# A change to a kernel

A Trainium2 kernel in raw Bass. Each change is traced through the code before it is run; then its result is given, and at the end why.

## The inputs

From the reference program:

~~~python
kernel_name = 'mk_adj_ffn_d1_adj_r2_523c96'
~~~

The reference program's inputs, by name, type and shape:

~~~text
x: float32 [4096, 512]
adj: float32 [4096, 4096]
L0_gnn_key: float32 [4096, 512]
L0_gnn_value: float32 [4096, 512]
L0_gnn_Wq: float32 [512, 512]
L0_gnn_bq: float32 [512]
L0_gnn_Wk: float32 [512, 512]
L0_gnn_bk: float32 [512]
L0_gnn_Wv: float32 [512, 512]
L0_gnn_bv: float32 [512]
L0_gnn_Wm: float32 [512, 512]
L0_gnn_bm: float32 [512]
L0_ffn_Wg: float32 [512, 8]
L0_ffn_bg: float32 [8]
L0_ffn_We: float32 [8, 512, 512]
L0_ffn_be: float32 [8, 512]
~~~

## The kernel

This version passes the check below. Parts that the changes do not touch are left out, as marked.

~~~python
from contextlib import ExitStack
import concourse.bass as bass
from concourse import mybir
F32 = mybir.dt.float32
F16 = mybir.dt.float16
U32 = mybir.dt.uint32
ALU = mybir.AluOpType
ACT = mybir.ActivationFunctionType
AX_X = mybir.AxisListType.X
P = 128
NEG = -1e9
THRESHOLD = 1e-5
EPS = 1e-5
WS = 16.0
def graph_attention_moe_kernel(nc, x, adj, keyT, valueT, Wq, bq, Wk, bk, Wv, bv, WmT, bm, Wg, bg, WeT, be, outs):
    N, D = x.shape
    E = WeT.shape[0]
    KC = D // P
    T = N // P
    GT = D // P
# ... lines 21 to 23 left out
    C = N // CW
    MT = CW // P
    HALVES = len(outs)
    TH = T // HALVES
    NH = N // HALVES
    REGION = TH + 1
    DUMMY = E * REGION
# ... lines 31 to 35 left out
    TOKS = 16
    ROW = D + 2
    RING = 16
    YB = 4
    BEHIND = 3
# ... lines 41 to 43 left out
    TABLE_STEPS = 25
    assert TOKS % RING == 0 and len(OF_HALF) == SEQ and LEAD + PAIRS == BLOCKS and (T % HALVES) == 0
    PIECES = 4
    WP = D // 2
    assert E * 2 == TH and E == C and CW == D
# ... lines 49 to 55 stand in the diff
            return ctx.enter_context(nc.sbuf_tensor(name, shape, dt))
        def sem(name):
            return ctx.enter_context(nc.semaphore(name))
        key_region = sb("key_region", [P, 2 * KC * N], F16)
        val_region = sb("val_region", [P, 2 * T * D], F16)
        work = sb("work", [P, WORK], F32)
# ... lines 62 to 65 left out
        raw = val_region[:, 0:8 * KC * D].bitcast(F32).rearrange("p (w k d) -> p w k d", w=4, k=KC)
        wq_raw, wk_raw, wv_raw, wmT_raw = (raw[:, i] for i in range(4))
        w_split = val_region[:, 8 * KC * D:16 * KC * D].rearrange("p (w h k d) -> p w h k d", w=4, h=2, k=KC)
        wq, wk, wv, wmT = (w_split[:, i] for i in range(4))
        taken = [0]
        def carve(words):
            at = taken[0]
            taken[0] += words
            assert taken[0] <= WORK, taken
            return work[:, at:at + words]
        foldA = carve(KC * D).bitcast(F16).rearrange("p (h k d) -> p h k d", h=2, k=KC)
        foldV = carve(KC * D).bitcast(F16).rearrange("p (h k d) -> p h k d", h=2, k=KC)
        key_in = carve(KC * GW).rearrange("p (k n) -> p k n", k=KC)
        val_in = carve(KC * GW).rearrange("p (k n) -> p k n", k=KC)
        x_in = carve(GT * D).rearrange("p (t d) -> p t d", t=GT)
        vT = carve(KC * GW).bitcast(F16).rearrange("p (h k n) -> p h k n", h=2, k=KC)
        xnT = carve(KC * GW).bitcast(F16).rearrange("p (h k n) -> p h k n", h=2, k=KC)
        r_junk = carve(D)
        q_out = carve(KC * GW).bitcast(F16).rearrange("p (t h k n) -> p t h k n", t=GT, h=2, k=KC)
        g_row = carve(D)
# ... lines 86 to 89 left out
        taken[0] = 0
        w = carve(N)
        p_split = carve(N).bitcast(F16).rearrange("p (c h n) -> p c (h n)", c=C, h=2)
        adj_in = carve(ADJ * CW).rearrange("p (c n) -> p c n", c=ADJ)
        pT = carve(PTR * MT * P).bitcast(F16).rearrange("p (b f n) -> p b f n", b=PTR, f=2 * MT)
        s_adj = carve(2 * CW).rearrange("p (b n) -> p b n", b=2)
        prob = carve(2 * CW).rearrange("p (b n) -> p b n", b=2)
        q_in = carve(KC * P).bitcast(F16).rearrange("p (h k n) -> p h k n", h=2, k=KC)
        row_split = carve(D).bitcast(F16)
        row_hi_part, row_lo_part = row_split[:, 0:D], row_split[:, D:2 * D]
        ynT = carve(KC * P).bitcast(F16).rearrange("p (f n) -> p f n", f=2 * KC)
# ... lines 101 to 109 stand in the diff
        k_real = q1_words[0:1, BLOCKS * E:BLOCKS * E + BLOCKS]
        is_spare = q1_words[0:1, BLOCKS * E + BLOCKS:BLOCKS * E + 2 * BLOCKS]
        later = q1_words[:, 0:P]
        passed = q1_words[:, P:P + 2 * E].rearrange("p (i e) -> p i e", i=2)
        assert BLOCKS * (E + 2) <= KC * P
        taken[0] = 0
        be_all = carve(E * D).rearrange("p (e d) -> p e d", e=E)
        tokT = carve(YB * KC * P).bitcast(F16).rearrange("p (b h k n) -> p b h k n", b=YB, h=2, k=KC)
        y_tmp = carve(2 * D).rearrange("p (b d) -> p b d", b=2)
        assert taken[0] <= 12288
        moe_words = val_region[:, :].bitcast(F32)
        y_out = moe_words[:, 0:RING * D].rearrange("p (b d) -> p b d", b=RING)
        tok_in = [work[:, at:at + ROW] for at in range(12288, 12288 + YB * ROW, ROW)]
        tok_in += [moe_words[:, at:at + ROW] for at in range(RING * D, RING * D + (TOKS - YB) * ROW, ROW)]
        row_last = moe_words[:, RING * D + (TOKS - YB) * ROW:RING * D + (TOKS - YB + 1) * ROW]
        assert len(tok_in) == TOKS and 12288 + YB * ROW <= 14848
        ident = sb("ident", [P, P], F32)
        ones = sb("ones", [P, P], F32)
        neg_half = sb("neg_half", [P, GT], F32)
        c_row = sb("c_row", [P, D], F32)
# ... lines 130 to 142 left out
        moments = sb("moments", [P, GT, 2], F32)
        var_eps = sb("var_eps", [P, GT], F32)
        rstd = sb("rstd", [P, GT], F32)
# ... lines 146 to 164 left out
        picked = sb("picked", [P, E], F16)
        tri = sb("tri", [P, P], F32)
        tri_half = sb("tri_half", [P, P], F16)
        ones_half = sb("ones_half", [P, P], F16)
        row_ids = sb("row_ids", [P, TH], F32)
# ... lines 170 to 176 stand in the diff
        slots_u = sb("slots_u", [P, 2], U32)
        gate_last = sb("gate_last", [P, 2], F32)
        slots_last = sb("slots_last", [P, 2], U32)
        blocks_u = sb("blocks_u", [P, E], U32)
        blocks_f = [sb(f"blocks_f{i}", [P, E + E // 2], F32) for i in range(2)]
# ... lines 182 to 209 left out
        slots = [nc.dram_tensor(f"slots{h}", ((DUMMY + 1) * P, ROW), F32, kind="Internal").ap() for h in range(HALVES)]
# ... lines 211 to 270 left out
        exp_done = sem("exp_done")
        p_hi = sem("p_hi")
# ... lines 273 to 285 left out
        we_loaded = [sem(f"we_loaded{e}") for e in range(E)]
# ... lines 287 to 293 left out
        row_hi = sem("row_hi")
# ... lines 295 to 299 left out
        gate_mm = sem("gate_mm")
        gate_step = sem("gate_step")
        egap_done = sem("egap_done")
        pick_step = sem("pick_step")
        rank_mm = sem("rank_mm")
        slot_step = sem("slot_step")
        gate_put = sem("gate_put")
        slotted = sem("slotted")
        tables_step = sem("tables_step")
        slots_reset = sem("slots_reset")
        tables_done = sem("tables_done")
        overlaps_done = sem("overlaps_done")
        padded = [sem(f"padded{h}") for h in range(HALVES)]
        tok_loaded = [sem(f"tok_loaded{b}") for b in range(TOKS)]
        tok_meta = sem("tok_meta")
        tokT_mm = sem("tokT_mm")
        tokT_hi = sem("tokT_hi")
        tokT_lo = sem("tokT_lo")
        y_mm = sem("y_mm")
# ... lines 319 to 324 stand in the diff
            def __init__(self, first):
                self.first, self.h = first, OF_HALF[first]
                self.at = OF_HALF[:first].count(self.h) + self.h * BLOCKS
                self.b2, self.bank, self.b8, self.b16 = first % 2, first % YB, first % RING, first % TOKS
            def count(self, back=0):
                return self.first - back + 1
            def uses(self, n, back=0):
                return (self.first - back) // n + 1
            def added(self, back):
                return self.uses(RING, back) * 16 + PRIMED
            def has(self, back):
                return self.first >= back
            def beside(self, back):
                return self.has(back) and OF_HALF[self.first - back] == self.h
# ... lines 339 to 344 left out
        def _(sp):
# ... lines 346 to 349 left out
            with nc.allow_non_contiguous_dma(reason="small bias columns"):
# ... lines 351 to 353 left out
                sp.dma_start(bg_all[:, :], bg.rearrange("(a e) -> a e", a=1).to_broadcast([P, E])).then_inc(b_loaded, 16)
            sp.dma_start(bm_row, bm.rearrange("(a d) -> a d", a=1)).then_inc(b_loaded, 16)
            def load_group(g):
                sp.dma_start(val_in, valueT_v[:, :, bass.ds(g * GW, GW)]).then_inc(val_loaded, 16)
                sp.dma_start(x_in, x_groups[:, bass.ds(g * GT, GT), :]).then_inc(x_loaded, 16)
                sp.dma_start(key_in, keyT_v[:, :, bass.ds(g * GW, GW)]).then_inc(key_loaded, 16)
            load_group(0)
            with sp.Fori(0, G - 1) as g:
                sp.wait_ge(val_lo, g + 1)
                sp.dma_start(val_in, valueT_v[:, :, bass.ds(g * GW + GW, GW)]).then_inc(val_loaded, 16)
                sp.wait_ge(xnT_mm, g * GT + GT)
                sp.wait_ge(r_done, g * GT + GT)
                sp.dma_start(x_in, x_groups[:, bass.ds(g * GT + GT, GT), :]).then_inc(x_loaded, 16)
                sp.wait_ge(key_lo, g + 1)
                sp.dma_start(key_in, keyT_v[:, :, bass.ds(g * GW + GW, GW)]).then_inc(key_loaded, 16)
                sp.wait_ge(proj_lo, g * 8 + 8)
                sp.dma_start(q_dram[bass.ds(g * GT, GT)].rearrange("t p f -> p t f"),
# ... lines 371 to 385 left out
            def residual_io(t, h):
# ... lines 387 to 389 left out
                sp.dma_start(out_tiles[h][t - h * TH], x1_out).then_inc(x1_stored, 16)
# ... lines 391 to 394 left out
            def turn_probs(t, c):
                sp.wait_ge(p_lo, t * C + c + 1)
                settle()
                if not (is0(t) and c < PTR):
# ... lines 399 to 405 left out
            def attend_io(t, h=None, last=False):
                turn_probs(t - 1, 0)
                turn_probs(t - 1, 1)
                adjacency(t, 4)
                adjacency(t, 5)
                turn_probs(t - 1, 2)
                adjacency(t, 6)
                turn_probs(t - 1, 3)
                if h is not None:
                    residual_io(t - 2, h)
                adjacency(t, 7)
                for c in range(ADJ, C):
                    turn_probs(t - 1, c)
                    if not last and c < C - 1:
                        adjacency(t + 1, c - ADJ)
                    if c == 4 and h is not None:
                        turn_rows(t - 2)
                if not last:
                    sp.wait_ge(s_mm, t * C + C)
                    settle()
                    sp.dma_start(q_in, q_dram[t + 1]).then_inc(q_loaded, 16)
                    adjacency(t + 1, C - 1 - ADJ)
            def pad_regions(h):
                sp.wait_ge(tables_done, h + 1)
                for e in range(E):
                    at = sp.value_load(pad_at[0:1, h, e:e + 1], min_val=0, max_val=(DUMMY - 1) * P)
                    sp.dma_start(slots[h][bass.ds(at, P), :], pad_row[:, :]).then_inc(padded[h], 16)
            for c in range(ADJ, C):
                adjacency(0, c)
            for c in range(ADJ):
                adjacency(1, c)
            attend_io(1)
# ... lines 438 to 453 stand in the diff
                    sp.wait_ge(tokT_mm, st.count(TOKS))
                    sp.wait_ge(tok_meta, st.count(TOKS))
                at = sp.value_load(tab_row[0:1, bass.ds(st.at, 1)], min_val=0, max_val=DUMMY * P)
                sp.dma_start(tok_in[st.b16], slots[st.h][bass.ds(at, P), :]).then_inc(tok_loaded[st.b16], 16)
            def expert_ready(e):
                sp.wait_ge(we_loaded[e], 48)
                sp.sem_inc(we_ready, 1)
            sp.wait_ge(padded[0], 16 * E)
            for b in range(RING):
                sp.wait_ge(y_added[b], PRIMED)
            sp.wait_ge(slotted, 32 * TH)
# ... lines 465 to 467 left out
            sp.wait_ge(tables_done, 1)
# ... lines 469 to 475 left out
            sp.dma_start(out_tiles[1][TH - 1], x1_out).then_inc(x1_stored, 16)
# ... lines 477 to 494 left out
                load_block(st)
            expert_ready(6)
            load_block(lead[23])
            expert_ready(7)
            for st in lead[24:]:
                load_block(st)
            pad_regions(1)
            sp.wait_ge(slotted, 32 * T)
            sp.wait_ge(padded[1], 16 * E)
            for st in rest:
                load_block(st)
            for b in range(RING):
                sp.wait_ge(y_added[b], 16 * len(range(b, SEQ, RING)) + PRIMED)
        @block.gpsimd
        def _(pool):
# ... lines 510 to 518 left out
            nc.gpsimd.memset(tri[:, :], 1.0).then_inc(ident_step, 1)
            nc.gpsimd.memset(pad_row[:, :], 0.0).then_inc(ident_step, 1)
            pool.wait_ge(ident_step, 4)
            nc.gpsimd.affine_select(out=tri[:, :], in_=tri[:, :], compare_op=ALU.is_gt, fill=0.0, base=0,
                                    pattern=[[1, P]], channel_multiplier=-1).then_inc(pads_ready, 1)
            for dst, step, n, base, per_row in ((pad_row[:, D:D + 1], 0, 1, NH, 1), (block_no[:, :], -2, 2, 0, 1), (row_ids[:, :], P, TH, 0, 1),
# ... lines 525 to 528 left out
            for h in range(HALVES):
                for q in range(4):
                    rows = P // 4
                    part = slice(q * rows, (q + 1) * rows)
                    nc.gpsimd.dma_start(outs[h][NH + q * rows:NH + (q + 1) * rows, :], pad_row[part, 0:D]
                                        ).then_inc(y_added[8 * h + 2 * q], 16)
                    nc.gpsimd.dma_start(slots[h][DUMMY * P + q * rows:DUMMY * P + (q + 1) * rows, :], pad_row[part, :]
                                        ).then_inc(y_added[8 * h + 2 * q + 1], 16)
            with pool.Fori(0, G) as g:
                pool.wait_ge(var_done, g + 1)
                nc.gpsimd.tensor_tensor(rstd[:, :], var_eps[:, :], neg_half[:, :], ALU.pow).then_inc(rstd_done, 1)
            def settle():
                pool.sem_inc(wait_passed_pool, 1)
            def inverse_deviation(t):
                pool.wait_ge(yvar_done, t + 1)
                settle()
                nc.gpsimd.tensor_tensor(rstd[:, 0:1], var_eps[:, 0:1], neg_half[:, 0:1], ALU.pow).then_inc(yrstd_done, 1)
            def scatter_row(t, h, i):
                if i:
                    pool.wait_ge(slotted, t * 32 + 16)
# ... lines 549 to 555 stand in the diff
                settle()
                nc.gpsimd.indirect_dma_start(
                    out=slots[h], out_offset=bass.IndirectOffsetOnAxis(ap=where[:, i:i + 1], axis=0),
                    in_=row, in_offset=None).then_inc(slotted, 16)
            def scatter_rows(t, h):
                scatter_row(t, h, 0)
                scatter_row(t, h, 1)
            with pool.Fori(0, TH) as t:
                inverse_deviation(t)
                scatter_rows(t, 0)
            with pool.Fori(TH, T - 2) as t:
                inverse_deviation(t)
                scatter_rows(t, 1)
            inverse_deviation(T - 2)
            inverse_deviation(T - 1)
            def add_block(st):
                pool.wait_ge(y_scaled, st.count())
                settle()
# ... lines 574 to 581 stand in the diff
                        pool.wait_ge(y_added[(st.first - back) % RING], overlap + (st.added(back) - 16))
                        settle()
                nc.gpsimd.indirect_dma_start(
                    out=outs[st.h], out_offset=bass.IndirectOffsetOnAxis(ap=tok_id(st.b16), axis=0),
                    in_=y_out[:, st.b8, :], in_offset=None, compute_op=ALU.add).then_inc(y_added[st.b8], 16)
            for b in range(RING):
                pool.wait_ge(y_added[b], PRIMED)
                settle()
            pool.wait_ge(x1_stored, 16 * TH)
# ... lines 591 to 602 left out
        def _(act):
            def split_weights(pairs, loaded):
                for o in range(KC):
                    act.wait_ge(loaded[o], 32)
                    for dst, src in pairs:
                        nc.scalar.activation(dst[:, 0, o, :], src[:, o, :], ACT.Copy, scale=WS).then_inc(w_hi, 1)
            split_weights(((wq, wq_raw), (wk, wk_raw)), wqk_loaded)
            split_weights(((wv, wv_raw), (wmT, wmT_raw)), wvm_loaded)
            for i in range(2 * KC):
                act.wait_ge(fold_mm, i + 1)
                dst = (foldA if i < KC else foldV)[:, 0, i % KC, :]
                nc.scalar.activation(dst, ps[:, i, :], ACT.Copy, scale=1.0 / WS).then_inc(fold_hi, 1)
            def split_values(g):
                act.wait_ge(val_loaded, g * 16 + 16)
                if not is0(g):
                    act.wait_ge(proj_mm, g * 8 - 4)
                nc.scalar.activation(vT[:, 0], val_in, ACT.Copy).then_inc(val_hi, 1)
            def project(g, last=False):
                def turned(s):
                    act.wait_ge(xnT_mm, g * GT + s + 1)
                    if s == 0 and not is0(g):
                        act.wait_ge(proj_mm, g * 8)
                    nc.scalar.activation(xnT[:, 0, :, s * P:(s + 1) * P],
                                         tr_bank(s).rearrange("p (k n) -> p k n", k=KC), ACT.Copy).then_inc(xnT_hi, 1)
                for s in range(GT):
                    act.wait_ge(proj_mm, g * 8 + s + 1)
                    nc.scalar.activation(v[:, 0, g * GT + s, :], mm_bank(s), ACT.Copy).then_inc(proj_hi, 1)
# ... lines 630 to 633 left out
                for j in range(KC):
                    if j == (0 if last else 1):
                        act.wait_ge(key_loaded, g * 16 + 16)
                        nc.scalar.activation(kT[:, g, 0], key_in, ACT.Copy).then_inc(key_hi, 1)
                    act.wait_ge(proj_mm, g * 8 + 4 + j + 1)
                    if j == 0 and not is0(g):
# ... lines 640 to 645 left out
            with act.Fori(1, G - 1) as g:
                project(g)
            project(G - 1, last=True)
            def absolute(t, c):
                act.wait_ge(s_read, t * C + c + 1)
                if not is0(t):
                    act.wait_ge(p_hi, t * C - C + c + 1)
                nc.scalar.activation(w[:, c * CW:(c + 1) * CW], s_adj[:, c % 2, :], ACT.Abs).then_inc(abs_done, 1)
            def exponent(t, c):
                if c == 0:
                    act.wait_ge(bias_done, t + 1)
                if not (is0(t) and c < 2):
                    act.wait_ge(p_lo, t * C + c - 1)
                nc.scalar.activation(prob[:, c % 2, :], w[:, c * CW:(c + 1) * CW], ACT.Exp,
                                     bias=exp_bias[:, :], scale=1.0 / SS,
                                     accum_out=sum_part[:, c:c + 1]).then_inc(exp_done, 1)
                if not is0(t):
                    act.wait_ge(pT_loaded[c % PTR], (t - 1) * 16 * (C // PTR) + 16 * (c // PTR + 1))
                nc.scalar.activation(p_split[:, c, 0:CW], w[:, c * CW:(c + 1) * CW], ACT.Exp,
                                     bias=exp_bias[:, :], scale=1.0 / SS).then_inc(p_hi, 1)
# ... lines 666 to 677 left out
            def piece_high(i, q):
                act.wait_ge(piece_loaded, i * (PIECES * 16) + (q + 1) * 16)
                if not (is0(i) and q == 0):
                    act.wait_ge(piece_stored, i * (PIECES * 16) + q * 16)
                nc.scalar.activation(we_halves[:, 0, :], we_stage, ACT.Copy, scale=WS).then_inc(piece_hi, 1)
            def load_expert(e):
# ... lines 684 to 691 stand in the diff
                    exponent(t - 1, c)
                if stores:
                    store_piece(t - 3, 3)
                if splits:
                    load_piece(t - 2, 0)
                absolute(t, 0)
                if last:
                    load_expert(0)
                exponent(t - 1, 4)
                absolute(t, 1)
                if last:
                    load_expert(1)
                for c in range(5, C):
                    exponent(t - 1, c)
                absolute(t, 2)
                if splits:
                    piece_high(t - 2, 0)
                absolute(t, 3)
                if last:
                    load_expert(2)
                if splits:
                    store_piece(t - 2, 0)
                    load_piece(t - 2, 1)
                if routes:
                    split_rows(t - 2)
                absolute(t, 4)
                if splits:
                    piece_high(t - 2, 1)
                absolute(t, 5)
                if splits:
                    store_piece(t - 2, 1)
                    load_piece(t - 2, 2)
                absolute(t, 6)
                if splits:
                    piece_high(t - 2, 2)
                    store_piece(t - 2, 2)
                    load_piece(t - 2, 3)
                if routes and not last:
                    gap_exponent(t - 2)
                absolute(t, 7)
                if splits:
                    piece_high(t - 2, 3)
            def split_rows(t):
# ... lines 735 to 741 stand in the diff
            attend(1, False)
            attend(2, True, True)
            with act.Fori(3, TH + 2) as t:
                attend(t, True, True, True)
            attend(TH + 2, True, stores=True)
            with act.Fori(TH + 3, T - 1) as t:
                attend(t, True)
            act.wait_ge(piece_stored, 16 * PIECES * 2 * E)
            attend(T - 1, True)
            for c in range(C):
                exponent(T - 1, c)
# ... lines 753 to 760 stand in the diff
                if st.has(YB):
                    act.wait_ge(y_mm, st.count(YB))
                nc.scalar.activation(tokT[:, st.bank, 0], tokT_bank(st.b2).rearrange("p (k n) -> p k n", k=KC),
                                     ACT.Copy).then_inc(tokT_hi, 1)
            def block_gate(st):
                act.wait_ge(y_biased, st.count())
                if st.has(RING):
                    act.wait_ge(y_added[st.b8], st.added(RING))
                nc.scalar.activation(y_out[:, st.b8, :], y_tmp[:, st.b2, :], ACT.Copy,
# ... lines 770 to 773 left out
                block_hi(st)
            for st in lead:
                block_hi(st.ahead())
                block_gate(st)
                if st.first == 0:
# ... lines 779 to 786 stand in the diff
                    gap_exponent(T - 1)
            for st in rest:
                if st.first + AHEAD < SEQ:
                    block_hi(st.ahead())
                block_gate(st)
        @block.vector
        def _(dve):
            def settle():
                dve.sem_inc(wait_passed, 1)
            nc.vector.memset(ones[:, :], 1.0).then_inc(ones_ready, 1)
# ... lines 797 to 811 left out
            for wide, col in ((bk_wide, bk_col), (bv_wide, bv_col)):
                for k in range(KC):
                    nc.vector.tensor_scalar(wide[:, 0, k, :], ones[:, :], col[:, k:k + 1], None, ALU.mult)
            nc.vector.tensor_copy(bq_split[:, :, 0], bq_col[:, :]).then_inc(b_hi, 1)
            dve.wait_ge(b_hi, 1)
            for wide, col in ((bk_wide, bk_col), (bv_wide, bv_col)):
                for k in range(KC):
                    nc.vector.scalar_tensor_tensor(wide[:, 1, k, :], ones[:, :], col[:, k:k + 1], wide[:, 0, k, :],
# ... lines 820 to 846 left out
            def spread(g):
# ... lines 848 to 853 left out
                for s in range(GT):
                    last = nc.vector.bn_aggr(moments[:, s, :], stats[:, s, :])
                last.then_inc(moments_done, 1)
                dve.wait_ge(moments_done, g + 1)
                nc.vector.tensor_scalar(var_eps[:, :], moments[:, :, 1], EPS, None, ALU.add).then_inc(var_done, 1)
            def normalize(g):
                dve.wait_ge(rstd_done, g + 1)
                for s in range(GT):
                    nc.vector.tensor_scalar(x_in[:, s, :], x_in[:, s, :], moments[:, s, 0:1], rstd[:, s:s + 1],
                                            ALU.subtract, ALU.mult).then_inc(xn_done, 1)
            def project(g, last=False):
# ... lines 865 to 869 left out
                def key_bias(s):
                    dve.wait_ge(xn_done, g * GT + s + 1)
                    if not (is0(g) and s == 0):
# ... lines 873 to 886 left out
                nc.vector.tensor_copy(r_all[:, bass.ds(g * GT, GT)], r_tmp[:, :]).then_inc(r_kept, 1)
# ... lines 888 to 907 left out
            with dve.Fori(1, G - 1) as g:
# ... lines 909 to 911 left out
            def row_consts(t):
                nc.vector.tensor_copy(r_cur[:, :], r_all[:, bass.ds(t, 1)]).then_inc(rcur_done, 1)
# ... lines 914 to 933 left out
            def low_half(t, c):
                dve.wait_ge(p_hi, t * C + c + 1)
                nc.vector.tensor_tensor(p_split[:, c, CW:2 * CW], prob[:, c % 2, :], p_split[:, c, 0:CW],
                                        ALU.subtract).then_inc(p_lo, 1)
            def inverse_sum(t):
                dve.wait_ge(exp_done, t * C + C)
# ... lines 940 to 946 left out
            def residual(t):
# ... lines 948 to 950 left out
                if not is0(t):
                    dve.wait_ge(x1_stored, t * 16)
                nc.vector.scalar_tensor_tensor(x1_out, o_last if isl(t, T) else o_bank, inv_sum[:, :], x_res, ALU.mult,
# ... lines 954 to 960 left out
            def route_stats(t):
                dve.wait_ge(x1_done, t + 1)
                nc.vector.bn_stats(stats[:, 0, :], x1_out).then_inc(ystats_done, 1)
                dve.wait_ge(ystats_done, t + 1)
                settle()
                nc.vector.bn_aggr(moments[:, 0, :], stats[:, 0, :]).then_inc(ymom_done, 1)
                dve.wait_ge(ymom_done, t + 1)
# ... lines 968 to 982 stand in the diff
                def step(ins):
                    n[0] += 1
                    ins.then_inc(done, 1)
                    dve.wait_ge(done, t * per_tile + n[0])
# ... lines 987 to 998 left out
                step(nc.vector.max_index(top_idx[:, :], top8[:, :], logits[:, :]))
                step(nc.vector.tensor_copy(top_idx_f[:, :], top_idx[:, :]))
                step(nc.vector.tensor_tensor(gap[:, :], top8[:, 1:2], top8[:, 0:1], ALU.subtract))
            def route_gates(t):
# ... lines 1003 to 1008 stand in the diff
                step = stepper(pick_step, t, PICK_STEPS)
                nc.vector.tensor_scalar(pick[:, 0, :], iota_e[:, :], top_idx_f[:, 0:1], None, ALU.is_equal)
                step(nc.vector.tensor_scalar(pick[:, 1, :], iota_e[:, :], top_idx_f[:, 1:2], None, ALU.is_equal))
                step(nc.vector.tensor_tensor(picked[:, :], pick[:, 0, :], pick[:, 1, :], ALU.add))
            def route_slots(t, h):
                step = stepper(slot_step, t, SLOT_STEPS)
                dve.wait_ge(rank_mm, t + 1)
                step(nc.vector.tensor_tensor(slot_of[:, :], rank_bank, next_slot[:, :], ALU.add))
                for i in range(2):
                    step(nc.vector.tensor_tensor_reduce(out=slot_junk[:, :], in0=pick[:, i, :], in1=slot_of[:, :],
# ... lines 1019 to 1025 stand in the diff
            row0 = slice(0, 1)
            def count_blocks(h):
                step = stepper(tables_step, h, TABLE_STEPS)
                nc.vector.tensor_copy(pad_at[row0, h, :], next_slot[row0, :])
                step(nc.vector.scalar_tensor_tensor(blocks_u[:, :], next_slot[:, :], float(P - 1),
# ... lines 1031 to 1035 left out
                step(nc.vector.tensor_copy(blocks_f[0][:, Z:], blocks_u[:, :]))
                nc.vector.tensor_scalar(region_gap[:, :], blocks_f[0][:, Z:], -1.0, float(REGION), ALU.mult, ALU.add)
            def sum_blocks(h):
                step = stepper(tables_step, h, TABLE_STEPS, 4)
                for i, back in enumerate((1, 2, 4)):
                    src, dst = blocks_f[i % 2], blocks_f[(i + 1) % 2]
                    step(nc.vector.tensor_tensor(dst[:, Z:], src[:, Z:], src[:, Z - back:Z - back + E], ALU.add))
                if h:
                    step(nc.vector.tensor_scalar(nd[:, :], blocks_f[1][:, Z + E - 1:Z + E], -1.0, float(BLOCKS), ALU.mult, ALU.add))
                    nc.vector.tensor_scalar(k_real[:, :], iota_k[:, :], nd[row0, :], None, ALU.subtract)
                    nc.vector.tensor_scalar(spans[:, 2:4], block_no[:, :], nd[:, :], None, ALU.subtract)
                    step(nc.vector.tensor_scalar(blocks_f[0][:, Z:], blocks_f[1][:, Z:], nd[:, :], None, ALU.add))
                else:
                    nc.vector.tensor_copy(spans[:, 2:4], block_no[:, :])
            def spread_blocks(h):
                step = stepper(tables_step, h, TABLE_STEPS, 9 if h else 7)
                ends, k_of = (blocks_f[0], k_real) if h else (blocks_f[1], iota_k)
                per_step = lambda row: row.rearrange("p (a e) -> p a e", a=1).to_broadcast([1, BLOCKS, E])
                step(nc.vector.tensor_tensor(behind[:, :, :],
                                             iota_k[:, :].rearrange("p (b a) -> p b a", a=1).to_broadcast([1, BLOCKS, E]),
                                             per_step(ends[row0, Z:]), ALU.is_ge))
                step(nc.vector.reduce_sum(tab_f[:, 1, :], behind[:, :, :], AX_X))
                step(nc.vector.tensor_tensor(behind[:, :, :], behind[:, :, :], per_step(region_gap[row0, :]), ALU.mult))
                step(nc.vector.reduce_sum(tab_f[:, 0, :], behind[:, :, :], AX_X))
                step(nc.vector.tensor_tensor(tab_f[:, 0, :], tab_f[:, 0, :], k_of[:, :], ALU.add))
            def mark_blocks(h):
                step = stepper(tables_step, h, TABLE_STEPS, 14 if h else 12)
                if h:
                    step(nc.vector.tensor_scalar(is_spare[:, :], tab_f[:, 0, :], 0.0, None, ALU.is_lt))
                    step(nc.vector.scalar_tensor_tensor(tab_f[:, 0, :], is_spare[:, :], float(DUMMY + BLOCKS), tab_f[:, 0, :],
                                                        ALU.mult, ALU.add))
                step(nc.vector.tensor_scalar(tab_f[:, 0, :], tab_f[:, 0, :], float(DUMMY), None, ALU.min))
                of_half = slice(h * BLOCKS, (h + 1) * BLOCKS)
                nc.vector.tensor_scalar(tab_row[:, of_half], tab_f[:, 0, :], float(P), None, ALU.mult)
                nc.vector.tensor_scalar(tab_expert[:, of_half], tab_f[:, 1, :], float(E - 1), None, ALU.min
                                        ).then_inc(tables_done, 1)
            def span_blocks(h):
                step = stepper(tables_step, h, TABLE_STEPS, 17 if h else 13)
                for i, x in enumerate((x_k, x_ahead)):
                    last = nc.vector.tensor_scalar(passed[:, i, :], blocks_f[1][:, Z:], x, None, ALU.is_le)
                step(last)
                for i, at in enumerate((at_k, at_ahead)):
                    step(nc.vector.tensor_tensor_reduce(out=slot_junk[:, :], in0=passed[:, i, :], in1=region_gap[:, :],
                                                        scale=1.0, scalar=0.0, op0=ALU.mult, op1=ALU.add, accum_out=at))
                for x, at in ((x_k, at_k), (x_ahead, at_ahead)):
                    last = nc.vector.tensor_scalar(at, at, x, float(P), ALU.add, ALU.mult)
# ... lines 1082 to 1088 stand in the diff
                if h:
                    step(nc.vector.scalar_tensor_tensor(span, at_k, 0.0, span, ALU.is_lt, ALU.max))
                else:
                    step(nc.vector.scalar_tensor_tensor(span, last_tile, float(TH * E), span, ALU.is_ge, ALU.max))
# ... lines 1093 to 1107 stand in the diff
                    low_half(t - 1, c)
                row_consts(t)
                times_adj(t, 0)
                low_half(t - 1, 3)
                mask(t, 0)
# ... lines 1113 to 1127 left out
                if counts:
                    count_blocks(0)
                if h is not None:
                    route_rows(t - 2)
                times_adj(t, 4)
                inverse_sum(t - 1)
                if h is not None:
                    route_low(t - 2, h)
# ... lines 1136 to 1155 stand in the diff
                    route_gates(t - 2)
# ... lines 1157 to 1162 stand in the diff
                    route_slots(t - 2, h)
            attend(1)
            dve.wait_ge(pads_ready, 6)
            nc.vector.tensor_copy(tri_half[:, :], tri[:, :]).then_inc(halves_ready, 1)
            first_slots(0)
# ... lines 1168 to 1174 stand in the diff
                low_half(T - 1, c)
                if c == 0:
                    route_top2(T - 3)
                if c == 2:
                    route_gates(T - 3)
# ... lines 1180 to 1188 left out
            def block_lo(st):
                dve.wait_ge(tok_loaded[st.b16], st.uses(TOKS) * 16)
                if st.has(TOKS):
                    dve.wait_ge(y_added[st.b8], st.added(TOKS))
                nc.vector.tensor_copy(tok_id(st.b16), tok_in[st.b16][:, D:D + 1])
                nc.vector.tensor_copy(tok_gate(st.b16), tok_in[st.b16][:, D + 1:D + 2]).then_inc(tok_meta, 1)
# ... lines 1195 to 1197 left out
            def block_bias(st):
                e = dve.value_load(tab_expert[0:1, bass.ds(st.at, 1)], min_val=0, max_val=E - 1)
                dve.wait_ge(y_mm, st.count())
                if st.has(2):
                    dve.wait_ge(y_scaled, st.count(2))
                nc.vector.scalar_tensor_tensor(y_tmp[:, st.b2, :], y_bank(st.bank), 1.0 / WS, be_all[:, e, :],
# ... lines 1204 to 1208 left out
            dve.wait_ge(tables_done, 1)
            for st in lead:
# ... lines 1211 to 1233 left out
                if st.first == 15:
                    mark_blocks(1)
                if st.first == 16:
                    span_blocks(1)
            dve.wait_ge(tables_done, 2)
# ... lines 1239 to 1243 left out
        def _(pe):
# ... lines 1245 to 1273 left out
            nc.tensor.matmul(ps[:, 1, :], ones[0:1, :], bm_row[:, :], start=True, stop=False)
# ... lines 1275 to 1288 left out
            def project(g):
                def turn(s):
                    pe.wait_ge(xn_done, g * GT + s + 1)
                    if not is0(g):
# ... lines 1293 to 1299 left out
                for s in range(GT):
                    if s == 0:
                        pe.wait_ge(val_lo, g + 1)
                    if not is0(g):
# ... lines 1304 to 1317 left out
            with pe.Fori(1, G) as g:
                project(g)
            assert C == G and not C % 2
            def scores(t, c):
                q = q_in
                if is0(t):
# ... lines 1324 to 1328 left out
                elif c == 0:
                    pe.wait_ge(q_loaded, 16 if is0(t) else t * 16)
                if not (is0(t) and c < SB):
# ... lines 1332 to 1335 left out
            def times_values(t, c):
                pe.wait_ge(pT_loaded[c % PTR], t * 16 * (C // PTR) + 16 * (c // PTR + 1))
                if c == 0 and isl(t, T):
                    pe.wait_ge(s_read, T * C)
                elif c == 0 and not is0(t):
                    pe.wait_ge(x1_done, t)
                bank = o_last if isl(t, T) else o_bank
# ... lines 1343 to 1350 left out
            def gate_logits(t):
                pe.wait_ge(ynT_loaded, t * 16 + 16)
                if not is0(t):
# ... lines 1354 to 1362 left out
            def attend(t, routes):
                scores(t, 0)
                scores(t, 1)
                for c in range(C):
                    if c >= LAG:
                        times_values(t - 1, c - LAG)
                    elif routes:
                        times_values(t - 2, C + c - LAG)
                    if c == 6 and routes:
                        ranks(t - 2)
                    if c + 2 < C:
                        scores(t, c + 2)
                    if c == 4 and routes:
                        gate_logits(t - 2)
# ... lines 1377 to 1379 left out
            attend(1, False)
            pe.wait_ge(wg_lo, 1)
            pe.wait_ge(halves_ready, 1)
            with pe.Fori(2, T - 1) as t:
                attend(t, True)
# ... lines 1385 to 1403 left out
            def turn_block(st):
                pe.wait_ge(tok_loaded[st.b16], st.uses(TOKS) * 16)
                if st.has(2):
# ... lines 1407 to 1411 left out
            def multiply_block(st):
                e = pe.value_load(tab_expert[0:1, bass.ds(st.at, 1)], min_val=0, max_val=E - 1)
                pe.wait_ge(we_ready, e + 1)
                pe.wait_ge(tokT_lo, st.count())
                if st.has(YB):
# ... lines 1417 to 1424 left out
            pe.wait_ge(tables_done, 1)
# ... lines 1426 to 1438 left out
            pe.wait_ge(tables_done, 2)
# ... lines 1440 to 1443 left out
def kernel(x, adj, L0_gnn_key, L0_gnn_value, L0_gnn_Wq, L0_gnn_bq, L0_gnn_Wk, L0_gnn_bk, L0_gnn_Wv, L0_gnn_bv,
# ... lines 1445 to 1449 left out
    laid_out = {
# ... lines 1451 to 1455 left out
        "WeT": np.asarray(L0_ffn_We).transpose(0, 2, 1), "be": L0_ffn_be,
# ... lines 1457 to 1468 left out
~~~

## The check

Each version is built for the chip and then run in the instruction-level simulator with its race detector on. The run must end, and the outputs must be finite and agree with the reference within bounds. A version can fail by a data race, a semaphore race, a deadlock, NaN or inf, wrong values, a read of memory that it has not written, or a refusal by the build. The simulator fills memory that was never written with NaN and refuses most reads of bytes that still belong to an earlier tile.

## Change 1, to the kernel above

~~~diff
--- before.py
+++ after.py
@@ -49,7 +49,7 @@
     PRIMED = 16
     SS = WS * float(N) ** 0.5
     assert D == 512 and GW == 512 and SS == 1024.0
-    WORK = 17922
+    WORK = 17924
     ctx = ExitStack()
     with ctx:
         def sb(name, shape, dt):
@@ -101,9 +101,10 @@
         x_res = carve(D)
         x1_out = carve(D)
         row_buf = carve(ROW)
-        yn, row_id, row_gate = row_buf[:, 0:D], row_buf[:, D:D + 1], row_buf[:, D + 1:D + 2]
         q1_words = carve(KC * P)
         q_in1 = q1_words.bitcast(F16).rearrange("p (h k n) -> p h k n", h=2, k=KC)
+        carve(ROW - KC * P)
+        row_before = work[:, taken[0] - ROW:taken[0]]
         we_stage = q1_words[:, 0:WP]
         we_halves = q1_words[:, WP:2 * WP].bitcast(F16).rearrange("p (h o) -> p h o", h=2)
         behind = q1_words[0:1, 0:BLOCKS * E].rearrange("p (b e) -> p b e", b=BLOCKS)
@@ -170,7 +171,7 @@
         pad_row = sb("pad_row", [P, ROW], F32)
         region_start = sb("region_start", [P, E], F32)
         next_slot = sb("next_slot", [P, E], F32)
-        slots_after = tri[:, :].rearrange("p (t e) -> p t e", t=TH)
+        slots_after = [words[:, :].rearrange("p (t e) -> p t e", t=TH) for words in (tri, ones)]
         slot_of = sb("slot_of", [P, E], F32)
         slot_junk = sb("slot_junk", [P, E], F32)
         slots_f = sb("slots_f", [P, 2], F32)
@@ -319,6 +320,7 @@
         y_biased = sem("y_biased")
         y_scaled = sem("y_scaled")
         y_added = [sem(f"y_added{b}") for b in range(RING)]
+        row_at = lambda t: (row_last if isl(t, T) else row_before if isl(t, T - 1) else row_buf)
         is0 = lambda g: isinstance(g, int) and g == 0
         isl = lambda g, n: isinstance(g, int) and g == n - 1
         class Step:
@@ -438,16 +440,23 @@
             with sp.Fori(2, TH + 2) as t:
                 attend_io(t, 0)
             attend_io(TH + 2, 1)
+            attend_io(TH + 3, 1)
             pad_regions(0)
-            with sp.Fori(TH + 3, T - 1) as t:
+            with sp.Fori(TH + 4, T - 1) as t:
                 attend_io(t, 1)
             attend_io(T - 1, 1, last=True)
+            def load_bias(e):
+                sp.wait_ge(exp_done, (T - 1) * C + e + 1)
+                sp.wait_ge(p_hi, (T - 1) * C + e + 1)
+                sp.dma_start(be_all[:, e, :], be[e:e + 1, :].to_broadcast([P, D])).then_inc(we_loaded[e], 16)
             for c in range(5):
                 turn_probs(T - 1, c)
+                load_bias(c)
                 if c == 3:
                     residual_io(T - 2, 1)
             for c in range(5, C):
                 turn_probs(T - 1, c)
+                load_bias(c)
             turn_rows(T - 2)
             def load_block(st):
                 if st.has(TOKS):
@@ -549,7 +558,7 @@
                 else:
                     pool.wait_ge(slot_step, t * SLOT_STEPS + SLOT_STEPS)
                 settle()
-                row = row_last if isl(t, T) else row_buf
+                row = row_at(t)
                 gates, where = (gate_last, slots_last) if isl(t, T) else (gate, slots_u)
                 nc.gpsimd.tensor_copy(row[:, D + 1:D + 2], gates[:, i:i + 1]).then_inc(gate_put, 1)
                 pool.wait_ge(gate_put, t * 2 + i + 1)
@@ -574,8 +583,9 @@
                 if any(st.beside(back) for back in range(1, BEHIND)):
                     k = st.at - st.h * BLOCKS
                     overlap = pool.value_load(overlaps[k:k + 1, st.h:st.h + 1], min_val=0, max_val=16)
-                if st.has(BEHIND):
-                    pool.wait_ge(y_added[(st.first - BEHIND) % RING], st.added(BEHIND))
+                behind = next((back for back in range(BEHIND, 2 * BEHIND) if st.beside(back)), None)
+                if behind:
+                    pool.wait_ge(y_added[(st.first - behind) % RING], st.added(behind))
                     settle()
                 for back in range(1, BEHIND):
                     if st.beside(back):
@@ -684,8 +694,6 @@
                 act.wait_ge(s_mm, (T - 1) * C + e + 1)
                 for a in range(2):
                     nc.scalar.dma_start(we_parts[:, 2 * e + a], we_dram[2 * e + a]).then_inc(we_loaded[e], 16)
-            def load_bias(e):
-                nc.scalar.dma_start(be_all[:, e, :], be[e:e + 1, :].to_broadcast([P, D])).then_inc(we_loaded[e], 16)
             def attend(t, routes, splits=False, stores=False):
                 last = isl(t, T)
                 for c in range(4):
@@ -735,7 +743,7 @@
                 act.wait_ge(yn_done, t + 1)
                 if not is0(t):
                     act.wait_ge(ynT_loaded, t * 16)
-                nc.scalar.activation(row_hi_part, row_last[:, 0:D] if isl(t, T) else yn, ACT.Copy).then_inc(row_hi, 1)
+                nc.scalar.activation(row_hi_part, row_at(t)[:, 0:D], ACT.Copy).then_inc(row_hi, 1)
             def gap_exponent(t):
                 act.wait_ge(gate_step, t * GATE_STEPS + 6)
                 nc.scalar.activation(egap[:, :], gap[:, :], ACT.Exp).then_inc(egap_done, 1)
@@ -753,8 +761,6 @@
                 if c == 3:
                     gap_exponent(T - 3)
             act.wait_ge(p_hi, T * C)
-            load_bias(0)
-            load_bias(1)
             split_rows(T - 2)
             def block_hi(st):
                 act.wait_ge(tokT_mm, st.count())
@@ -779,8 +785,6 @@
                     split_rows(T - 1)
                 if st.first in (0, 2, 3, 4, 6):
                     load_expert((3, None, 4, 5, 6, None, 7)[st.first])
-                if st.first in (0, 1, 3, 4, 5, 6):
-                    load_bias((2, 3, None, 4, 5, 6, 7)[st.first])
                 if st.first == 1:
                     gap_exponent(T - 2)
                 if st.first == 8:
@@ -968,15 +972,15 @@
                 nc.vector.tensor_scalar(var_eps[:, 0:1], moments[:, 0, 1:2], EPS, None, ALU.add).then_inc(yvar_done, 1)
             def route_rows(t):
                 dve.wait_ge(yrstd_done, t + 1)
-                if not is0(t) and not isl(t, T):
+                if not is0(t) and not isl(t, T) and not isl(t, T - 1):
                     dve.wait_ge(slotted, t * 32)
-                nc.vector.tensor_scalar(row_last[:, 0:D] if isl(t, T) else yn, x1_out, moments[:, 0, 0:1], rstd[:, 0:1],
+                nc.vector.tensor_scalar(row_at(t)[:, 0:D], x1_out, moments[:, 0, 0:1], rstd[:, 0:1],
                                         ALU.subtract, ALU.mult).then_inc(yn_done, 1)
             def route_low(t, h):
                 dve.wait_ge(row_hi, t + 1)
-                last = isl(t, T)
-                nc.vector.tensor_copy(row_last[:, D:D + 1] if last else row_id, row_ids[:, bass.ds(t - h * TH, 1)])
-                nc.vector.tensor_tensor(row_lo_part, row_last[:, 0:D] if last else yn, row_hi_part,
+                row = row_at(t)
+                nc.vector.tensor_copy(row[:, D:D + 1], row_ids[:, bass.ds(t - h * TH, 1)])
+                nc.vector.tensor_tensor(row_lo_part, row[:, 0:D], row_hi_part,
                                         ALU.subtract).then_inc(row_lo, 1)
             def stepper(done, t, per_tile, first=0):
                 n = [first]
@@ -1003,6 +1007,8 @@
                 gates = gate_last if isl(t, T) else gate
                 step = stepper(gate_step, t, GATE_STEPS, 6)
                 dve.wait_ge(egap_done, t + 1)
+                if isl(t, T - 1):
+                    dve.wait_ge(slotted, t * 32)
                 step(nc.vector.tensor_scalar(den[:, :], egap[:, :], 1.0, None, ALU.add))
                 step(nc.vector.reciprocal(gates[:, 0:1], den[:, :]))
                 step(nc.vector.tensor_tensor(gates[:, 1:2], gates[:, 0:1], egap[:, :], ALU.mult))
@@ -1019,7 +1025,7 @@
                                                         scale=1.0, scalar=0.0, op0=ALU.mult, op1=ALU.add,
                                                         accum_out=slots_f[:, i:i + 1]))
                 step(nc.vector.tensor_tensor(next_slot[:, :], count_bank, next_slot[:, :], ALU.add))
-                nc.vector.tensor_copy(slots_after[:, bass.ds(t - h * TH, 1), :],
+                nc.vector.tensor_copy(slots_after[h][:, bass.ds(t - h * TH, 1), :],
                                       next_slot[:, :].rearrange("p (a e) -> p a e", a=1))
                 step(nc.vector.tensor_copy((slots_last if isl(t, T) else slots_u)[:, :], slots_f[:, :]))
             Z = E // 2
@@ -1082,7 +1088,7 @@
                 step(last)
                 step(nc.vector.tensor_scalar(at_k, at_k, float(P - 1), None, ALU.add))
                 for at, tile in ((at_k, last_tile), (at_ahead, first_tile)):
-                    step(nc.vector.tensor_scalar(later, slots_after.rearrange("p t e -> p (t e)"), at, None, ALU.is_le))
+                    step(nc.vector.tensor_scalar(later, slots_after[h].rearrange("p t e -> p (t e)"), at, None, ALU.is_le))
                     step(nc.vector.reduce_sum(tile, later, AX_X))
                 step(nc.vector.tensor_tensor(span, last_tile, first_tile, ALU.subtract))
                 step(nc.vector.tensor_scalar(span, span, float(TH), None, ALU.is_ge))
@@ -1093,15 +1099,13 @@
                 nc.vector.tensor_scalar(overlaps[:, h:h + 1], span, 16.0, None, ALU.mult
                                         ).then_inc(overlaps_done, 1)
             def first_slots(h):
-                if h:
-                    dve.wait_ge(tables_done, h)
                 nc.vector.tensor_copy(next_slot[:, :], region_start[:, :]).then_inc(slots_reset, 1)
                 dve.wait_ge(slots_reset, h + 1)
             def piece_low(i, q):
                 dve.wait_ge(piece_hi, i * PIECES + q + 1)
                 nc.vector.scalar_tensor_tensor(we_halves[:, 1, :], we_stage, WS, we_halves[:, 0, :],
                                                ALU.mult, ALU.subtract).then_inc(piece_lo, 1)
-            def attend(t, h=None, counts=False):
+            def attend(t, h=None, counts=False, spreads=False):
                 splits = h == 0
                 last = isl(t, T)
                 for c in range(3):
@@ -1136,20 +1140,18 @@
                 mask(t, 4)
                 if splits:
                     piece_low(t - 2, 1)
-                if counts:
+                if spreads:
                     dve.wait_ge(piece_stored, 16 * PIECES * 2 * E)
                     sum_blocks(0)
                 times_adj(t, 5)
                 mask(t, 5)
-                if counts:
+                if spreads:
                     spread_blocks(0)
                 times_adj(t, 6)
                 mask(t, 6)
                 if splits:
                     piece_low(t - 2, 2)
                 if counts:
-                    mark_blocks(0)
-                    span_blocks(0)
                     first_slots(1)
                 if h is not None and not last:
                     route_top2(t - 2)
@@ -1157,6 +1159,9 @@
                 times_adj(t, 7)
                 mask(t, 7)
                 softmax_bias(t)
+                if spreads:
+                    mark_blocks(0)
+                    span_blocks(0)
                 if splits:
                     piece_low(t - 2, 3)
                 if h is not None and not last:
@@ -1168,7 +1173,8 @@
             with dve.Fori(2, TH + 2) as t:
                 attend(t, 0)
             attend(TH + 2, 1, counts=True)
-            with dve.Fori(TH + 3, T - 1) as t:
+            attend(TH + 3, 1, spreads=True)
+            with dve.Fori(TH + 4, T - 1) as t:
                 attend(t, 1)
             attend(T - 1, 1)
             for c in range(5):
~~~

### Trace

1. Hunks in order.
 - `WORK` goes 17922 to 17924.
 - `carve(ROW - KC * P)` and `row_before` lay a 514-word row over `q1_words` plus 2 words.
 - `slots_after` becomes a pair over `tri` and `ones`.
 - `row_at(t)` selects the row buffer.
 - SP: `pad_regions(0)` runs one tile later, and `load_bias` moves from ACT to SP.
 - Pool: `row_at` in the scatter, and a new `behind` wait in `add_block`.
 - ACT: `load_bias` goes, and `split_rows` uses `row_at`.
 - DVE: route functions use `row_at`, and the `slotted` wait for T-2 moves to `route_gates`.
 - DVE: `first_slots` loses its `tables_done` wait, and the half-0 tables are spread over tiles 18 and 19.

2. Sizes. D=512, KC=4, E=C=8 with CW=512, so N=4096, T=32, TH=16, ROW=514. The carve adds 2 words. `row_before` covers the 512 words of `q1_words` plus the pad, and `WORK` grows by the same 2. Growth is 8 bytes per partition, so no space sum is needed. `row_at` names `isl` before its definition, but a lambda resolves it at call time.

3. Do the deferred tables read overwritten data? `count_blocks(0)` runs at tile 18 and copies `next_slot` into `pad_at` and `blocks_u`. `first_slots(1)` then resets `next_slot` on the same engine, after stepped instructions that follow the `pad_at` copy. The printed parts of `sum_blocks`, `spread_blocks`, `mark_blocks` and `span_blocks` read `blocks_f`, `region_gap` and `slots_after[0]`, not `next_slot`. `route_slots(16,1)` at tile 18 now writes `slots_after[1]`, so tile 19 still reads half 0 intact in `tri`. That closes, and also explains why the second array exists.

4. Is `ones` still needed at tile 18? Printed readers are the wide bias products on DVE and `ones[0:1, :]` in the PE setup, both before attention. No printed later reader exists. Some PE lines are left out, so this closes on the printed lines only.

5. Does `behind` in `q1_words` collide with weight staging at tile 19? `sum_blocks(0)` is preceded by `dve.wait_ge(piece_stored, 16 * PIECES * 2 * E)`, which covers every piece store. The `behind` write follows it. ACT's last piece store belongs to `attend(TH + 2, True, stores=True)`, tile 18, so the wait can be met.

6. Can SP and DVE lock each other at tile 19? SP finishes `attend_io(19, 1)` and then waits in `pad_regions(0)` for `tables_done` 1. DVE increments it in `mark_blocks(0)` after `softmax_bias(19)`. Tile 19's adjacency has been issued by then, and DVE needs nothing from tile 20 first. No cycle.

7. `load_bias(e)` on SP writes `be_all[:, e, :]`, words 512e to 512e+511, which is `w` chunk e. `exponent(T-1, e)` reads that chunk twice. SP waits `exp_done` and `p_hi` at 31*8+e+1, covering both reads. `we_loaded[e]` still gets 32 from weights and 16 from bias, and the printed wait is for the full 48. Two queues feed one semaphore, but the wait needs every increment. No fault.

8. `add_block`. The local name `behind` does not touch the outer tensor. In a run of one half, block n waits for n-3, and Pool already waited for n-4 at block n-1. With alternating halves it waits for n-4, and n-6 was waited for at n-2. If alternation ended in a run of one half, the first single block q would wait q-3; q+1 would find q-2 in the other half and wait q-3; q+2 would wait q-1. Blocks 1 or 2 back on the same half still get the `overlap` wait. Accumulation stays ordered.

9. T-2 = 30 in its new row. `route_rows(30)` no longer waits for `slotted`. It writes `row_before`, while tile 29's scatter still reads `row_buf`, so the removal is safe for the row. `gate` and `slots_u` remain shared with tile 29. `route_gates(30)` waits `slotted` 960, which is 30 tiles of 32, before writing `gate`; `slots_u` is written later. All 514 words have a writer: `route_rows` 0 to 511, `route_low` 512, Pool's gate copy 513.

10. Who writes `row_before` next? The scatter of tile 30 is an indirect DMA whose `in_=row` reads all of it, twice. The other names on those bytes are `k_real`, `is_spare`, `behind`, `later` and `passed`. DVE writes them again for half 1: `k_real` in `sum_blocks(1)`, `behind` in `spread_blocks(1)`, `is_spare` in `mark_blocks(1)` at `st.first == 15`, `passed` and `later` in `span_blocks(1)` at 16. Before the change tile 30 used `row_buf`, so no scatter read those words.

11. Does anything make DVE wait for `slotted` 31*32 = 992 before those writes? `route_rows(31)` skips the wait by `not isl(t, T)`. `route_gates(31)` waits only when `isl(t, T - 1)`, which is tile 30. `route_slots` waits `rank_mm`. `yrstd_done` for tile 31 comes from `inverse_deviation(T - 1)`, which Pool issues before the code that follows the scatter loops. None orders the tile-30 scatter.

12. Could the block pipeline supply the order? For blocks below 16, `block_bias` waits `y_mm` and `y_scaled`, and `block_gate` waits no `y_added`, so Pool may lag. `block_lo` for block 16 onward waits `y_added` of the block 16 earlier, so near step 15 only the first few adds are known complete. The tile-30 scatter cannot start until `gap_exponent(T - 2)`, issued by ACT at `st.first == 1`, has led through `route_gates` and `route_slots`. An early add does not establish that this scatter has completed. The Trainium skill's DMA page states that nothing orders DMAs across the 16 engines and that the completion semaphore is the order available. SP waits `slotted` 32*T only after its lead loads.

13. The exact places of Pool's last scatters (591 to 602) and of `sum_blocks(1)` in the DVE lead (1211 to 1233) are left out. A `slotted` wait there would close the hazard. No printed line supplies one, and the earlier layout did not need it for these bytes.

14. Weighing. Tables, bias loads, accumulation order and the T-2 gate wait hold. The riskiest access is the half-1 table scratch overwriting `q1_words` while tile 30's scatter may still read it as `row_before`; its release is not ordered in the printed lines. In time the two may lie far apart, but a race detector needs an order. The forecast is a data race, with doubt left by the unseen lines.

Verdict before the run: it fails with a data race (chance of passing: 40 in 100).

### Result

The version failed with a data race.

~~~text
RaceCondition: Single-core race (core 0)
WRITE(work) without proper synchronization with prior op READ(work) that updates slotted to 992, but this WRITE only waited on slotted >= 960. The prior op is SDMA packets on SWDGE queue 0 (qPoolDynamic) engines 0,1,2,3,4,5,6,7,8,9,10,11,12,13,14,15 (#82 on engine 0).
Prior Instruction I-2634 :  PL DMACopy out=[dt.float32@slots1_set:[[514, 17536], [1, 514]]] in=[dt.float32@work_set+17410:[[17924, 128], [1, 514]], dt.uint32@slots_u_set+1:[[2, 128], [1, 1]], R[Pool_last_index_2632]] queue=qPoolDynamic mode=Copy oob_is_err=True cce_op=AluOpType.bypass single_packet=False ant_dge_precooked=False  update:S[slotted]+=16
Current Instruction I-7675 : DVE TensorScalarPtr wait:S[tables_step]>=33 out=[dt.float32@work_set+17722:[[17924, 1], [1, 39]]] in=[dt.float32@iota_k_set:[[39, 1], [1, 39]], dt.float32@nd_set:[[1, 1], [1, 1]]] op0=AluOpType.subtract reverse0=False op1=AluOpType.bypass reverse1=False apply_transpose=False is_tensor_scalar_addr=False is_scalar_tensor_tensor=False is_tensor_tensor_scan=False negate_second_output=False 
~~~

## Trying a fix

Steps 10 to 12 found this fault. The 992 is the prior READ's: the second tile-30 scatter from `row_before`, work word 17410. The current WRITE, `k_real` at 17722 in `sum_blocks(1)`, knows only 960, from `route_gates(30)`. The repair must supply 992 on DVE, with tile 31's increments ordered behind it.

~~~diff
--- before.py
+++ after.py
@@ -557,4 +557,6 @@
                     pool.wait_ge(slotted, t * 32 + 16)
                 else:
+                    if isl(t, T):
+                        pool.wait_ge(slotted, t * 32)
                     pool.wait_ge(slot_step, t * SLOT_STEPS + SLOT_STEPS)
                 settle()
@@ -1048,4 +1050,5 @@
                     step(nc.vector.tensor_tensor(dst[:, Z:], src[:, Z:], src[:, Z - back:Z - back + E], ALU.add))
                 if h:
+                    dve.wait_ge(slotted, (T - 1) * 32)
                     step(nc.vector.tensor_scalar(nd[:, :], blocks_f[1][:, Z + E - 1:Z + E], -1.0, float(BLOCKS), ALU.mult, ALU.add))
                     nc.vector.tensor_scalar(k_real[:, :], iota_k[:, :], nd[row0, :], None, ALU.subtract)
~~~

DVE now passes `slotted` 992 before `k_real`, and `behind`, `is_spare`, `passed` and `later` follow on the same engine. Pool passes 992 before tile 31 adds to `slotted`, so partial increments of tile 31 cannot fill DVE's count. The remaining risk is a deadlock if Pool's left-out lines place the tile-30 scatter behind a block that DVE reaches only after `sum_blocks(1)`; the likely earlier placement makes this small. A hidden second fault is also possible. Chance of passing: 82 in 100.

The patched version passed the check.

The run confirms that the two waits together close the race and bring no deadlock; neither was tested alone, and the patched version was not run on a chip. The order is real: `k_real` now follows tile 30's scatters. Given up is any overlap of those scatters with tile 31's first, because Pool waits for them. The forecast's placement of Pool's scatters was a guess at left-out lines. The new `behind` wait in `add_block` deserves a check too.

## Why change 1 failed

An engine may rewrite a DMA's source when the write is ordered behind a wait for the count that the DMA's completion brings, whether that wait is on the same engine or on one whose later signal it has waited for. The Trainium skill's DMA page gives this semaphore as the ordering available, and only its full increment shows that the transfer is over.

Before the change tile 30's row was in `row_buf`, so no scatter read the table scratch and no such wait was needed. The change left a chip no such order either, so overwritten source words could reach the `slots1` rows; whether the timing would hit it was not run.

The wait on Pool belongs to the same rule. Among DMA increments, one that a wait for at least a count does not count must be ordered after the wait or after the increments counted. Tile 31's are ordered after tile 30's by that wait.

The trace in hindsight. Steps 10 and 11 decided it, and what they find holds: the first lists the later writers of the row's bytes, the second finds no wait that orders them.

Step 8 claims too much: it checks where alternation ends but not where it begins. If p is the first block of the other half after a run of one half, p+1 waits for p-2 and p+3 waits for p-1. Block p-3, for which p itself waited before the change, then gets no unconditional wait from them, so "n-6 was waited for at n-2" does not hold for n = p+3. Step 14 repeats the claim when it says that the accumulation order holds. The patched version keeps that code and its run reported no race. Step 10's list of names on the bytes also leaves out `q_in1`, `we_stage` and `we_halves`, whose printed writes all come before tile 30's row.

Step 12's timing argument leaned on the lead order, and step 13 named the left-out lines (591 to 602, 1211 to 1233) as able to close the hazard; the result shows that no wait there did. Step 4, on later readers of `ones`, rested on printed lines only; the patched version leaves that array as the change made it, and its run passed.

To carry over. When a DMA source row is moved onto reused scratch, list every later writer of those bytes under its other names and check that each is ordered behind a wait for the DMA's full completion count, here 992 and not the previous tile's 960. One such wait before the first of them is enough for the writers that follow it on the same engine.
